# A change to a kernel

A Trainium2 kernel in Tile for eight cores. Each change is traced through the code before it is run; then its result is given, and at the end why.

## The inputs

From the reference program:

~~~python
kernel_name = 'mk_xattn_seq_d1_seqx_r4_2646a0'
~~~

The reference program's inputs, by name, type and shape, before any split over the cores:

~~~text
x: bfloat16 [2, 1024, 256]
ctx_1024: bfloat16 [2, 77, 256]
L0_xattn_sa_wq: bfloat16 [256, 256]
L0_xattn_sa_bq: bfloat16 [256]
L0_xattn_sa_wk: bfloat16 [256, 256]
L0_xattn_sa_bk: bfloat16 [256]
L0_xattn_sa_wv: bfloat16 [256, 256]
L0_xattn_sa_bv: bfloat16 [256]
L0_xattn_sa_wo: bfloat16 [256, 256]
L0_xattn_sa_bo: bfloat16 [256]
L0_xattn_ca_wq: bfloat16 [256, 256]
L0_xattn_ca_bq: bfloat16 [256]
L0_xattn_ca_wk: bfloat16 [256, 256]
L0_xattn_ca_bk: bfloat16 [256]
L0_xattn_ca_wv: bfloat16 [256, 256]
L0_xattn_ca_bv: bfloat16 [256]
L0_xattn_ca_wo: bfloat16 [256, 256]
L0_xattn_ca_bo: bfloat16 [256]
L0_xattn_ln1_g: bfloat16 [256]
L0_xattn_ln1_b: bfloat16 [256]
L0_xattn_ln2_g: bfloat16 [256]
L0_xattn_ln2_b: bfloat16 [256]
L0_xattn_ln3_g: bfloat16 [256]
L0_xattn_ln3_b: bfloat16 [256]
L0_xattn_router_w: bfloat16 [256, 8]
L0_xattn_router_b: bfloat16 [8]
L0_xattn_e_w1: bfloat16 [8, 256, 1024]
L0_xattn_e_b1: bfloat16 [8, 1024]
L0_xattn_e_w2: bfloat16 [8, 1024, 256]
L0_xattn_e_b2: bfloat16 [8, 256]
~~~

## The kernel

This version passes the check below.

~~~python
import numpy as np
import ml_dtypes
import concourse.bass as bass
import concourse.tile as tile
from concourse import mybir
BF = mybir.dt.bfloat16
F32 = mybir.dt.float32
U32 = mybir.dt.uint32
AF = mybir.ActivationFunctionType
ALU = mybir.AluOpType
D, H, HD, FF, E = 256, 16, 16, 1024, 8
SK = 77
CAP = 64
NEG = -1.0e30
def input_shard_spec():
    return {
        "x": ("core_a", None, None),
        "ctx_1024": ("core_a", None, None),
    }
def _tables():
    p = np.arange(128)
    cols = {}
    cols["i32"] = (p[:, None] == np.arange(32)[None, :]).astype(np.float32)
    cols["tri"] = (p[:, None] < p[None, :]).astype(np.float32) + 128.0 * np.eye(128)
    cols["iota"] = np.tile(128 + np.arange(CAP)[None, :], (128, 1))
    ind = np.zeros((128, 8, CAP))
    for f in range(8):
        ind[f, f, :] = 1.0
    cols["ind"] = ind.reshape(128, 8 * CAP)
    cols["mask8"] = np.where(p[:, None] // 16 == np.arange(8)[None, :], 0.25, 0.0)
    off, parts, o = {}, [], 0
    for k, v in cols.items():
        off[k] = (o, o + v.shape[1])
        o += v.shape[1]
        parts.append(v)
    tab = np.concatenate(parts, axis=1).astype(ml_dtypes.bfloat16)
    k = np.arange(128)
    msk = np.stack(
        [
            np.where((p[:, None] < 32) & (k[None, :] > 4 * p[:, None] + r), NEG, 0.0)
            for r in range(4)
        ]
    ).astype(ml_dtypes.bfloat16)
    return tab, off, msk, np.eye(128).astype(ml_dtypes.bfloat16)
def kernel(tc, ins, outs):
    nc = tc.nc
    I = {k.replace("L0_xattn_", ""): v[tuple(slice(None) for _ in v.shape)] for k, v in ins.items()}
    out = outs[0][:, :, :]
    tab_np, off, msk_np, id_np = _tables()
    tab_d = nc.inline_tensor(tab_np, name="ctab")
    msk_d = nc.inline_tensor(msk_np, name="cmask")
    id_d = nc.inline_tensor(id_np, name="cident")
    ET = mybir.EngineType
    psS_cm = tc.psum_pool(name="psS", bufs=4)
    with (
        tc.sbuf_pool(name="sb", bufs=1) as sb,
        tc.psum_pool(name="psC", bufs=1) as psC,
        tc.manual_schedule(engines={ET.PE, ET.Activation, ET.DVE, ET.Pool, ET.SP}),
    ):
        psS = psS_cm.__enter__()
        st, F, W, R = {}, {}, {}, {}
        def S(shape, dt=BF, name=None, bufs=None):
            return sb.tile(shape, dt, name=name, tag=name, bufs=bufs)
        def pbig(dt=F32, shape=(128, 512)):
            return psS.tile(list(shape), dt, name="big", tag="big")
        def pcb(dt=F32, shape=(128, 512)):
            return psC.tile(list(shape), dt, name="cb", tag="cb", bufs=2)
        def psm(shape, dt=F32, t=0):
            if t == 0:
                return psC.tile(shape, dt, name="sm", tag="sm")
            return st["psE"].tile(shape, dt, name="smb", tag="smb")
        x = I["x"][0]
        x_sb = S([128, 8, D], name="x_sb")
        xv = x.rearrange("(j p) d -> p j d", p=128)
        identt = S([128, 128], name="ident")
        ident = identt[:]
        nc.sync.dma_start(out=x_sb[:, 0:4, :], in_=xv[:, 0:4, :])
        nc.scalar.dma_start(out=identt[:], in_=id_d[:, :])
        def loadw(eng, name):
            t = S([128, 2, D], name=name)
            eng.dma_start(out=t[:], in_=I[name].rearrange("(k p) n -> p k n", p=128))
            W[name] = t
        cols = S([128, 16], name="cols")
        CN = ["sa_bq", "sa_bk", "ca_bq", "ca_bk", "ln1_g", "ln1_b", "ln2_g", "ln2_b"]
        def loadcol(eng, name):
            i = CN.index(name)
            with nc.allow_non_contiguous_dma(reason="small bias columns"):
                eng.dma_start(out=cols[:, 2 * i : 2 * i + 2], in_=I[name].rearrange("(k p) -> p k", p=128))
        def loadrow(eng, name, n=D):
            t = S([128, n], name=name + "_r")
            eng.dma_start(out=t[:], in_=I[name].unsqueeze(0).broadcast_to([128, n]))
            R[name] = t
        loadw(nc.scalar, "sa_wq")
        loadw(nc.sync, "sa_wk")
        loadcol(nc.gpsimd, "sa_bq")
        loadcol(nc.gpsimd, "sa_bk")
        tab = S([128, tab_np.shape[1]], name="tab")
        def T(k):
            return tab[:, off[k][0] : off[k][1]]
        zer = S([128, 512], name="zer")
        nc.vector.memset(zer[:], 0.0)
        dum = S([128, 1], F32, name="dum")
        nc.scalar.activation(dum[:], zer[:, 0:1], AF.Exp)
        nc.sync.dma_start(out=tab[:], in_=tab_d[:, :])
        r_act = nc.scalar.partition_id() % 4
        r_pe = nc.tensor.partition_id() % 4
        mskt = S([128, 128], name="mskt")
        nc.scalar.dma_start(out=mskt[:], in_=msk_d[bass.ds(r_act, 1)][0])
        nc.sync.dma_start(out=x_sb[:, 4:8, :], in_=xv[:, 4:8, :])
        loadw(nc.sync, "sa_wv")
        loadrow(nc.gpsimd, "sa_bv")
        xq = S([128, 2, D], name="xq")
        xqv = x.rearrange("(t p r) d -> r p t d", r=4, t=2)
        nc.scalar.dma_start(out=xq[:], in_=xqv[bass.ds(r_act, 1)][0])
        loadw(nc.sync, "sa_wo")
        ctx_sb = S([SK, D], name="ctx_sb")
        nc.sync.dma_start(out=ctx_sb[:], in_=I["ctx_1024"][0])
        for n in ["ca_wk", "ca_wv", "ca_wq", "ca_wo"]:
            loadw(nc.sync, n)
        V = S([128, 8, H, 17], name="V")
        V2 = S([SK, H, 17], name="V2")
        mhalf = S([128, 1], F32, name="mhalf")
        nc.gpsimd.memset(mhalf[:], -0.5)
        nc.gpsimd.memset(V[:, :, :, 16:17], 1.0)
        nc.gpsimd.memset(V2[:, :, 16:17], 1.0)
        loadrow(nc.gpsimd, "sa_bo")
        for n in ["ca_bk", "ca_bq", "ln1_g", "ln1_b", "ln2_g", "ln2_b"]:
            loadcol(nc.gpsimd, n)
        for n in ["ca_bv", "ln1_g", "ln1_b", "ca_bo", "ln2_g", "ln2_b", "ln3_g", "ln3_b"]:
            loadrow(nc.gpsimd, n)
        rw = S([128, 2, E], name="rw")
        nc.sync.dma_start(out=rw[:], in_=I["router_w"].rearrange("(k p) n -> p k n", p=128))
        loadrow(nc.sync, "router_b", E)
        b1s = S([64, 128], name="b1s")
        nc.sync.dma_start(out=b1s[:], in_=I["e_b1"].rearrange("e (f p) -> (e f) p", p=128))
        w1, w2 = [], []
        for c in range(4):
            a = S([128, 2, 2, FF], name=f"w1_{c}")
            nc.sync.dma_start(out=a[:], in_=I["e_w1"][2 * c : 2 * c + 2].rearrange("e (k p) f -> p e k f", p=128))
            w1.append(a)
        b2t = S([128, 4, D], name="b2t")
        b2v = I["e_b2"].rearrange("(c h) d -> h c d", h=2)
        for hh in range(2):
            nc.sync.dma_start(out=b2t[64 * hh : 64 * hh + 64], in_=b2v[hh].unsqueeze(0).broadcast_to([64, 4, D]))
        for c in range(4):
            b = S([128, 2, 8, D], name=f"w2_{c}")
            nc.sync.dma_start(out=b[:], in_=I["e_w2"][2 * c : 2 * c + 2].rearrange("e (f p) d -> p e f d", p=128))
            w2.append(b)
        Pd = {}
        for d, nh in ((1, 4), (2, 8), (3, 16)):
            for h0 in range(0, H, nh):
                P = S([128, nh, 128], name=f"P{d}_{h0}")
                nc.vector.memset(P[:, :, 0 : 32 * d], 0.0)
                Pd[d, h0] = P
        colf = S([128, 16], F32, name="colf")
        mask8 = S([128, 8], F32, name="mask8")
        def C(name, k):
            i = 2 * CN.index(name) + k
            return colf[:, i : i + 1]
        wu = pbig()
        for i in range(6):
            nc.tensor.matmul(wu[:], zer[:, 0:128], zer[:], start=True, stop=True)
        xT = S([128, 2, 1024], name="xT")
        KT = S([128, 2, 1024], name="KT")
        QZ = S([128, 2, 2, 8, 128], name="QZ")
        Qs = S([128, 2, 2, 128], name="Qs")
        def x_transpose(hh):
            for k in range(2):
                ps = pcb(BF)
                for j in range(4):
                    nc.tensor.transpose(ps[:, j * 128 : (j + 1) * 128], x_sb[:, 4 * hh + j, k * 128 : (k + 1) * 128], ident)
                sl = slice(hh * 512, hh * 512 + 512)
                if k == 0:
                    nc.vector.tensor_copy(xT[:, k, sl], ps[:])
                else:
                    nc.scalar.copy(xT[:, k, sl], ps[:])
        def key_mm(hh, m):
            sl = slice(hh * 512, hh * 512 + 512)
            pk = pcb()
            for k in range(2):
                nc.tensor.matmul(pk[:], W["sa_wk"][:, k, m * 128 : (m + 1) * 128], xT[:, k, sl], start=(k == 0), stop=(k == 1))
            if hh == 0:
                nc.scalar.activation(KT[:, m, sl], pk[:], AF.Identity, bias=C("sa_bk", m))
            else:
                nc.vector.tensor_scalar(KT[:, m, sl], pk[:], C("sa_bk", m), None, ALU.add)
        def query_mm(t):
            ps = psm([128, 2, 128])
            for m in range(2):
                for k in range(2):
                    xTr = xT[:, k, t * 512 : (t + 1) * 512].rearrange("p (q r) -> p r q", r=4)[:, bass.ds(r_pe, 1), :]
                    nc.tensor.matmul(ps[:, m : m + 1, :], W["sa_wq"][:, k, m * 128 : (m + 1) * 128], xTr, start=(k == 0), stop=(k == 1))
            return ps
        def query_ev(t, m, ps):
            nc.vector.tensor_scalar(Qs[:, m, t, :], ps[:, m, :], C("sa_bq", m), None, ALU.add)
        def query_mask(t, m, eng):
            if eng is nc.gpsimd:
                for a in range(8):
                    eng.tensor_scalar(QZ[:, m, t, a, :], Qs[:, m, t, :], mask8[:, a : a + 1], 1.0, ALU.mult, ALU.mult)
            else:
                for h in range(2):
                    eng.tensor_tensor(QZ[:, m, t, 4 * h : 4 * h + 4], Qs[:, m, t, :].unsqueeze(1).broadcast_to([128, 4, 128]), T("mask8")[:, 4 * h : 4 * h + 4].unsqueeze(2).broadcast_to([128, 4, 128]), ALU.mult)
        def values(kb2):
            ps = pcb()
            for u in range(2):
                kb = kb2 * 2 + u
                for k in range(2):
                    nc.tensor.matmul(ps[:, 256 * u : 256 * u + 256], xT[:, k, kb * 128 : (kb + 1) * 128], W["sa_wv"][:, k, :], start=(k == 0), stop=(k == 1))
            bvb = R["sa_bv"][:].rearrange("p (h e) -> p h e", h=H)
            for u in range(2):
                nc.vector.tensor_tensor(V[:, kb2 * 2 + u, :, 0:16], ps[:, 256 * u : 256 * u + 256].rearrange("p (h e) -> p h e", h=H), bvb, ALU.add)
        def attn(t):
            nkb = 4 * t + 4
            offd = [(kb, 128, h0, 4) for h0 in range(0, H, 4) for kb in range(4 * t)]
            diag = [(4 * t, 128, h0, 4) for h0 in range(0, H, 4)]
            diag1 = [(4 * t + 1, 96, h0, 4) for h0 in range(0, H, 4)]
            if t == 0:
                units = diag[0:2] + diag1[0:2] + diag[2:4] + diag1[2:4]
            else:
                units = offd + diag + diag1
            units += [(4 * t + 2, 64, h0, 8) for h0 in (0, 8)] + [(4 * t + 3, 32, 0, 16)]
            def scores(u):
                kb, n, h0, nh = u
                dg = kb >= 4 * t
                Sp = pbig()
                i32 = T("i32").unsqueeze(1)
                o = Sp[:, 0 : nh * n].rearrange("p (a q) -> p a q", a=nh)
                for m in range(h0 // 8, (h0 + nh - 1) // 8 + 1):
                    a0 = max(h0, 8 * m)
                    a1 = min(h0 + nh, 8 * m + 8)
                    om = o[:, a0 - h0 : a1 - h0]
                    nc.tensor.matmul(om, KT[:, m, kb * 128 : (kb + 1) * 128], QZ[:, m, t, a0 - 8 * m : a1 - 8 * m, 128 - n :], start=True, stop=not dg)
                    if dg:
                        nc.tensor.matmul(om[:, :, 0:32], mskt[:], i32.broadcast_to([128, a1 - a0, 32]), start=False, stop=True)
                P = S([128, 4, 128], name="Pf", bufs=10) if n == 128 else Pd[(128 - n) // 32, h0]
                nc.scalar.activation(P[:, :, 128 - n :], o, AF.Exp)
                return P
            def pv(u, P):
                kb, n, h0, nh = u
                for a in range(nh):
                    nc.tensor.matmul(acc[:, h0 + a, :], P[:, a, :], V[:, kb, h0 + a, :], start=False, stop=(kb == nkb - 1), skip_group_check=True)
            def cost(u):
                return (u[1] * u[3] + 61) / 1200.0 + 0.01
            lag = 6 if t == 0 else 3
            N = len(units)
            Ps = [scores(u) for u in units[0:3]]
            yield 0.3
            for i in range(N + lag):
                if i + 3 < N:
                    Ps.append(scores(units[i + 3]))
                if i == N - 3:
                    st["sdone", t] = True
                if i == lag:
                    acc = psS.tile([128, H, 17], F32, name="acc", tag="acc", bufs=1)
                    st["acc", t] = acc
                    nc.tensor.matmul(acc[:], zer[:, 0:128], zer[:, 0:272].rearrange("p (h e) -> p h e", h=H), start=True, stop=False, skip_group_check=True)
                if i >= lag:
                    pv(units[i - lag], Ps[i - lag])
                yield cost(units[i]) if i < N else 0.1
        def norm_proj(t, acc, wo, res, nm):
            rs = S([128, H], F32, name="rs" + nm)
            nc.vector.reciprocal(rs[:], acc[:, :, 16])
            on = S([128, H, HD], name="on" + nm)
            for k in range(2):
                hs = slice(8 * k, 8 * k + 8)
                nc.vector.tensor_tensor(on[:, hs, :], acc[:, hs, 0:16], rs[:, hs].unsqueeze(2).broadcast_to([128, 8, HD]), ALU.mult)
            yield 0.9
            while "xr" not in st:
                yield 0.2
            ps = psm([128, 2, 128], BF, t=t)
            onf = on[:].rearrange("p h e -> p (h e)")
            for k in range(2):
                nc.tensor.transpose(ps[:, k, :], onf[:, k * 128 : (k + 1) * 128], ident)
            oT = S([128, 2, 128], name="oT" + nm)
            nc.vector.tensor_copy(oT[:], ps[:])
            yield 0.7
            pw = psm([128, D], t=t)
            nc.tensor.matmul(pw[:], ident, res, start=True, stop=False)
            for k in range(2):
                nc.tensor.matmul(pw[:], oT[:, k, :], wo[:, k, :], start=False, stop=(k == 1))
            st["pw"] = pw
        def ln_stats(y, nm):
            s6 = S([128, 6], F32, name="st" + nm)
            nc.vector.bn_stats(s6[:], y)
            mv = S([128, 2], F32, name="mv" + nm)
            nc.vector.bn_aggr(mv[:], s6[:])
            rstd = S([128, 1], F32, name="rstd" + nm)
            ve = S([128, 1], F32, name="ve" + nm)
            nc.vector.tensor_scalar(ve[:], mv[:, 1:2], 1e-5, None, ALU.add)
            nc.gpsimd.tensor_tensor(rstd[:], ve[:], mhalf[:], ALU.pow)
            return mv, rstd
        def ln_z(t, y, nm):
            mv, rstd = ln_stats(y[:], nm)
            z = S([128, D], name="z" + nm)
            for k in range(2):
                ks = slice(k * 128, k * 128 + 128)
                nc.vector.tensor_scalar(z[:, ks], y[:, ks], mv[:, 0:1], rstd[:], ALU.subtract, ALU.mult)
            yield 2.9
            ps = psm([128, 2, 128], BF, t=t)
            for k in range(2):
                nc.tensor.transpose(ps[:, k, :], z[:, k * 128 : (k + 1) * 128], ident)
            zT = S([128, 2, 128], name="zT" + nm)
            nc.vector.tensor_copy(zT[:], ps[:])
            st["z"] = (z, zT)
        def affine(z, g, b, nm):
            xg = S([128, D], F32, name="xg" + nm)
            nc.gpsimd.tensor_tensor(xg[:], z[:], R[g][:], ALU.mult)
            xn = S([128, D], name="xn" + nm)
            nc.gpsimd.tensor_tensor(xn[:], xg[:], b, ALU.add)
            return xn
        def cross(t, zT):
            nm = f"c{t}"
            q2 = S([128, 2, 128], name="q2" + nm)
            ps = psm([128, 2, 128], t=t)
            for m in range(2):
                for k in range(2):
                    nc.tensor.matmul(ps[:, m, :], F["wq"][:, k, m * 128 : (m + 1) * 128], zT[:, k, :], start=(k == 0), stop=(k == 1))
            for m in range(2):
                nc.vector.tensor_scalar(q2[:, m, :], ps[:, m, :], F["bq"][:, m : m + 1], None, ALU.add)
            yield 1.0
            P2 = S([SK, 16, 128], name=f"P2{t}")
            for g in range(4):
                Sp = pcb()
                for a in range(4):
                    nc.tensor.matmul(Sp[0:SK, a * 128 : (a + 1) * 128], K2[:, g // 2, 4 * (g % 2) + a, :], q2[:, g // 2, :], start=True, stop=True)
                nc.scalar.activation(P2[:, 4 * g : 4 * g + 4, :].rearrange("p a q -> p (a q)"), Sp[0:SK], AF.Exp)
                yield 0.55 if g < 3 else 0.9
            acc = psm([128, H, 17], t=t)
            for m in range(2):
                for a in range(8):
                    nc.tensor.matmul(acc[:, m * 8 + a, :], P2[:, m * 8 + a, :], V2[:, m * 8 + a, :], start=True, stop=True)
            st["acc2"] = acc
        def route(t, z, zT, x2):
            nm = f"r{t}"
            ps = psm([128, E], t=t)
            for k in range(2):
                nc.tensor.matmul(ps[:], zT[:, k, :], F["rw"][:, k, :], start=(k == 0), stop=(k == 1))
            lg = S([128, E], F32, name="lg" + nm)
            nc.vector.tensor_tensor(lg[:], ps[:], F["rb"][:], ALU.add)
            mx = S([128, E], F32, name="mx" + nm)
            nc.vector.max(mx[:], lg[:])
            M = S([128, E], name="M" + nm)
            nc.vector.tensor_scalar(M[:], lg[:], mx[:, 1:2], None, ALU.is_ge)
            yield 0.9
            pp = psm([128, E], t=t)
            nc.tensor.matmul(pp[:], T("tri"), M[:], start=True, stop=True)
            Sel = S([128, E, CAP], name="Sel" + nm)
            for h in range(2):
                es = slice(4 * h, 4 * h + 4)
                nc.vector.tensor_tensor(Sel[:, es], T("iota").unsqueeze(1).broadcast_to([128, 4, CAP]), pp[:, es].unsqueeze(2).broadcast_to([128, 4, CAP]), ALU.is_equal)
            Xg = S([128, 2, E, CAP], name="Xg" + nm)
            st["Xg", t] = Xg
            yield 0.7
            pb = [pcb(), pcb()]
            for h in range(2):
                es = slice(4 * h, 4 * h + 4)
                cs = slice(256 * h, 256 * h + 256)
                for k in range(2):
                    nc.tensor.matmul(pb[k][:, cs], z[:, k * 128 : (k + 1) * 128], Sel[:, es].rearrange("p e s -> p (e s)"), start=True, stop=True)
                nc.vector.tensor_scalar(Xg[:, 0, es].rearrange("p e s -> p (e s)"), pb[0][:, cs], C("ln2_g", 0), C("ln2_b", 0), ALU.mult, ALU.add)
                nc.scalar.activation(Xg[:, 1, es].rearrange("p e s -> p (e s)"), pb[1][:, cs], AF.Identity, bias=C("ln2_b", 1), scale=C("ln2_g", 1))
            st["routed", t] = True
            yield 0.6
            dm = S([128, E], F32, name="dm" + nm)
            nc.vector.tensor_scalar(dm[:], mx[:], mx[:, 0:1], None, ALU.subtract)
            th = S([128, E], F32, name="th" + nm)
            nc.scalar.activation(th[:], dm[:], AF.Tanh, scale=0.5)
            yield 0.4
            num = S([128, E], F32, name="num" + nm)
            nc.vector.tensor_scalar(num[:], th[:], 1.0, None, ALU.add)
            den = S([128, E], F32, name="den" + nm)
            nc.vector.tensor_scalar(den[:], th[:], -1.0, 1.0, ALU.mult, ALU.add)
            rd = S([128, E], F32, name="rd" + nm)
            nc.vector.reciprocal(rd[:], den[:])
            ex = S([128, E], F32, name="ex" + nm)
            nc.vector.tensor_tensor(ex[:], num[:], rd[:], ALU.mult)
            yield 0.4
            sm = S([128, 1], F32, name="sm" + nm)
            nc.vector.reduce_sum(sm[:], ex[:], axis=mybir.AxisListType.X)
            rsm = S([128, 1], F32, name="rsm" + nm)
            nc.vector.reciprocal(rsm[:], sm[:])
            yield 0.3
            dd = S([128, 1], F32, name="dd" + nm)
            nc.vector.tensor_scalar(dd[:], ex[:, 1:2], ex[:, 0:1], rsm[:], ALU.subtract, ALU.mult)
            tt = S([128, 1], F32, name="tt" + nm)
            nc.scalar.activation(tt[:], dd[:], AF.Tanh, scale=-0.5)
            yield 0.5
            w2nd = S([128, 1], F32, name="wts" + nm)
            nc.vector.tensor_scalar(w2nd[:], tt[:], -0.5, 0.5, ALU.mult, ALU.add)
            f1 = S([128, E], F32, name="f1" + nm)
            nc.vector.tensor_scalar(f1[:], lg[:], mx[:, 0:1], tt[:], ALU.is_ge, ALU.mult)
            f2 = S([128, E], F32, name="f2" + nm)
            nc.vector.scalar_tensor_tensor(f2[:], M[:], w2nd[:], f1[:], ALU.mult, ALU.add)
            SW = S([128, E, CAP], name="SW" + nm)
            nc.gpsimd.tensor_tensor(SW[:], Sel[:], f2[:].unsqueeze(2).broadcast_to([128, E, CAP]), ALU.mult)
            yield 2.2
            pt = psm([128, 4, 128], BF, t=t)
            swf = SW[:].rearrange("p e s -> p (e s)")
            for c in range(4):
                nc.tensor.transpose(pt[:, c, :], swf[:, c * 128 : (c + 1) * 128], ident)
            SWT = S([128, 4, 128], name="SWT" + nm)
            nc.vector.tensor_copy(SWT[:], pt[:])
            st["SWT", t] = SWT
        def chain(t):
            yield from norm_proj(t, st["acc", t], W["sa_wo"], xr[:, t, :], f"a{t}")
            yield from ln_z(t, st["pw"], f"l1{t}")
            z1, z1T = st["z"]
            while "crossready" not in st:
                yield 0.2
            xr2 = affine(z1, "ln1_g", F["lb"][:], f"l1{t}")
            yield 0.4
            yield from cross(t, z1T)
            st["crossed", t] = True
            yield 0.5
            yield from norm_proj(t, st["acc2"], W["ca_wo"], xr2[:], f"b{t}")
            yield from ln_z(t, st["pw"], f"l2{t}")
            z2, z2T = st["z"]
            x2 = affine(z2, "ln2_g", R["ln2_b"][:], f"l2{t}")
            st["x2", t] = x2
            yield 0.4
            yield from route(t, z2, z2T, x2)
        def moe(t):
            nm = f"m{t}"
            hT = {}
            def up(e):
                c, u = divmod(e, 2)
                if u == 0:
                    hT[c] = S([128, 2, 8, CAP], name=f"hT_{c}")
                ph = psE.tile([128, 8, CAP], F32, name="ph", tag="ph", bufs=3)
                for f in range(8):
                    for k in range(2):
                        nc.tensor.matmul(ph[:, f, :], w1[c][:, u, k, f * 128 : (f + 1) * 128], Xg[:, k, e, :], start=(k == 0), stop=(k == 1))
                hb = S([128, 8, CAP], F32, name="hb", bufs=3)
                nc.vector.tensor_tensor(hb[:], ph[:], F["b1"][:, e * 8 : e * 8 + 8].unsqueeze(2).broadcast_to([128, 8, CAP]), ALU.add)
                nc.scalar.activation(hT[c][:, u], hb[:], AF.Gelu)
            def down(c):
                pe = psE.tile([128, D], F32, name="pe", tag="pe", bufs=1)
                for f in range(8):
                    for u in range(2):
                        nc.tensor.matmul(pe[64 * u : 64 * u + 64, :], hT[c][:, u, f, :], w2[c][:, u, f, :], start=(f == 0), stop=(f == 7), skip_group_check=True)
                eo = S([128, D], name=f"eo_{c}")
                nc.vector.tensor_tensor(eo[:], pe[:], b2t[:, c, :], ALU.add)
                return eo
            def scatter(c, eo):
                nc.tensor.matmul(st["py", t][:], st["SWT", t][:, c, :], eo[:], start=False, stop=(c == 3), skip_group_check=True)
            Xg = st["Xg", t]
            dt = 0.62
            for e in range(4):
                up(e)
                yield dt
            py = psm([128, D])
            st["py", t] = py
            nc.tensor.matmul(py[:], ident, st["x2", t][:], start=True, stop=False, skip_group_check=True)
            prev = None
            for c in range(4):
                eo = down(c)
                yield 1.2
                for e in (2 * c + 4, 2 * c + 5):
                    if e < 8:
                        up(e)
                        yield dt
                if prev is not None:
                    scatter(*prev)
                prev = (c, eo)
            yield 0.3
            scatter(*prev)
            mv, rstd = ln_stats(py[:], nm)
            t1 = S([128, D], F32, name="t1" + nm)
            nc.vector.scalar_tensor_tensor(t1[:], py[:], mv[:, 0:1], R["ln3_g"][:], ALU.subtract, ALU.mult)
            yo = S([128, D], name="yo" + nm)
            nc.vector.scalar_tensor_tensor(yo[:], t1[:], rstd[:], R["ln3_b"][:], ALU.mult, ALU.add)
            st["yo", t] = yo
        def gather(t):
            yo = st["yo", t]
            ev = S([128, 8, D], name=f"every{t}")
            with tc.collective(replica_groups=[list(range(8))], shared_outs=[ev[:]], sems=1) as cc:
                (recv,) = cc.sems
                cc.remote_dma_broadcast_einops(ev[:], yo[:], remote_sem=recv, repeat="R p f -> S p R f")
                cc.wait_inc(recv, 16, acquire=[ev[:]])
            ov = out.rearrange("b (t p r) d -> t p b (r d)", t=2, r=4)[t]
            nc.sync.dma_start(out=ov, in_=ev[:].rearrange("p (b r) d -> p b (r d)", b=2))
        xr = S([128, 2, D], name="xr")
        ctxT = S([128, 2, SK], name="ctxT")
        K2s = S([128, 2, SK], name="K2s")
        K2 = S([128, 2, 8, SK], name="K2")
        def second_half():
            pq = query_mm(1)
            query_ev(1, 0, pq)
            query_mask(1, 0, nc.vector)
            query_ev(1, 1, pq)
            query_mask(1, 1, nc.gpsimd)
            yield 1.6
            values(0)
            yield 0.8
            values(1)
            yield 1.0
            key_mm(1, 0)
            yield 0.8
            key_mm(1, 1)
            nc.vector.tensor_copy(colf[:, 4:16], cols[:, 4:16])
            F["wq"] = S([128, 2, D], name="wqf")
            F["rw"] = S([128, 2, E], name="rwf")
            F["bq"] = S([128, 2], F32, name="bqf")
            F["rb"] = S([128, E], F32, name="rbf")
            for k in range(2):
                nc.vector.tensor_scalar(F["wq"][:, k, :], W["ca_wq"][:, k, :], C("ln1_g", k), None, ALU.mult)
                nc.vector.tensor_scalar(F["rw"][:, k, :], rw[:, k, :], C("ln2_g", k), None, ALU.mult)
            yield 0.9
            values(2)
            yield 0.9
            values(3)
            yield 0.9
            for t in range(2):
                nc.gpsimd.tensor_tensor(xr[:, t, :], xq[:, t, :], R["sa_bo"][:], ALU.add)
            st["xr"] = True
            F["lb"] = S([128, D], F32, name="lb")
            ps = pcb(BF, (128, 2, 512))
            for k in range(2):
                nc.tensor.transpose(ps[:, k, 0:SK], ctx_sb[:, k * 128 : (k + 1) * 128], ident[0:SK, 0:SK])
            nc.vector.tensor_copy(ctxT[:], ps[:, :, 0:SK])
            yield 0.8
            ps = pcb()
            for m in range(2):
                for k in range(2):
                    nc.tensor.matmul(ps[:, m * 256 : m * 256 + SK], W["ca_wk"][:, k, m * 128 : (m + 1) * 128], ctxT[:, k, :], start=(k == 0), stop=(k == 1))
            for m in range(2):
                nc.vector.tensor_scalar(K2s[:, m, :], ps[:, m * 256 : m * 256 + SK], C("ca_bk", m), None, ALU.add)
            for m in range(2):
                nc.vector.tensor_tensor(K2[:, m], K2s[:, m, :].unsqueeze(1).broadcast_to([128, 8, SK]), T("mask8").unsqueeze(2).broadcast_to([128, 8, SK]), ALU.mult)
            nc.gpsimd.tensor_tensor(F["lb"][:], R["ln1_b"][:], R["ca_bo"][:], ALU.add)
            yield 0.8
            ps = pcb()
            for k in range(2):
                nc.tensor.matmul(ps[0:SK, 0:D], ctxT[:, k, :], W["ca_wv"][:, k, :], start=(k == 0), stop=(k == 1))
            nc.vector.tensor_tensor(V2[:, :, 0:16], ps[0:SK, 0:D].rearrange("p (h e) -> p h e", h=H), R["ca_bv"][0:SK, :].rearrange("p (h e) -> p h e", h=H), ALU.add)
            yield 0.8
            ps = pcb()
            cb_ = 2 * CN.index("ln1_b")
            for m in range(2):
                for k in range(2):
                    nc.tensor.matmul(ps[:, m : m + 1], W["ca_wq"][:, k, m * 128 : (m + 1) * 128], cols[:, cb_ + k : cb_ + k + 1], start=(k == 0), stop=(k == 1))
            nc.vector.tensor_tensor(F["bq"][:], ps[:, 0:2], colf[:, 4:6], ALU.add)
            cb_ = 2 * CN.index("ln2_b")
            for k in range(2):
                nc.tensor.matmul(ps[:, 256 : 256 + E], cols[:, cb_ + k : cb_ + k + 1].broadcast_to([128, 128]), rw[:, k, :], start=(k == 0), stop=(k == 1))
            nc.vector.tensor_tensor(F["rb"][:], ps[:, 256 : 256 + E], R["router_b"][:], ALU.add)
            yield 0.8
            ps = pcb(BF, (128, 2, 512))
            nc.tensor.transpose(ps[:, 0, 0:64], b1s[:], ident[0:64, 0:64])
            F["b1"] = S([128, 64], F32, name="b1c")
            nc.vector.tensor_copy(F["b1"][:], ps[:, 0, 0:64])
            st["crossready"] = True
        def run(streams, until=None):
            while streams and not (until and until()):
                s = min(streams, key=lambda v: v[0])
                try:
                    s[0] += next(s[1])
                except StopIteration:
                    streams.remove(s)
                    st["end", id(s[1])] = s[0]
                    st["now"] = s[0]
            return streams
        x_transpose(0)
        nc.vector.tensor_copy(colf[:, 0:4], cols[:, 0:4])
        pq = query_mm(0)
        query_ev(0, 0, pq)
        query_mask(0, 0, nc.vector)
        query_ev(0, 1, pq)
        query_mask(0, 1, nc.vector)
        nc.vector.tensor_copy(mask8[:], T("mask8"))
        for m in range(2):
            key_mm(0, m)
        x_transpose(1)
        a0 = attn(0)
        sh = [0.5, second_half()]
        ss = [[0.0, a0], sh]
        run(ss, lambda: ("sdone", 0) in st)
        a1 = attn(1)
        ss.append([ss[0][0] + 0.3, a1])
        run(ss, lambda: not any(v[1] is a0 for v in ss))
        c0 = [st["now"], chain(0)]
        ss.append(c0)
        run(ss, lambda: not any(v[1] is a1 for v in ss))
        now = st["now"]
        psS_cm.__exit__(None, None, None)
        with tc.psum_pool(name="psE", bufs=1, reuse_waits="tile") as psE:
            st["psE"] = psE
            c1 = [now, chain(1)]
            ss.append(c1)
            run(ss, lambda: ("routed", 0) in st and ("crossed", 1) in st)
            m0 = [c1[0], moe(0)]
            ss.append(m0)
            run(ss, lambda: ("yo", 0) in st)
            gather(0)
            run(ss, lambda: ("routed", 1) in st)
            m1 = [c1[0], moe(1)]
            ss.append(m1)
            run(ss)
            gather(1)
~~~

## The check

Each version is built for the chip and then run in the instruction-level simulator with its race detector on. The run must end, and the outputs must be finite and agree with the reference within bounds. A version can fail by a data race, a semaphore race, a deadlock, NaN or inf, wrong values, a read of memory that it has not written, or a refusal by the build. The simulator fills memory that was never written with NaN and refuses most reads of bytes that still belong to an earlier tile. Tile gives a tile its slot at its first write; tiles of one tag take their slots in the order in which the code first writes them, while other ready work may be reordered; a deadlock over slots is found when the kernel is built. The race detector takes semaphore waits and drains, with what follows from them, as order. Queue order serves between TensorE's matmuls and transposes, except in the row-tile case below; on another engine it does not order a compute instruction's write after an earlier compute instruction's read, whatever the distance. It also counts as data races, when nothing orders them, two engines on one PSUM bank and 32-partition quadrant, reads included; two matmuls from different row tiles of one tiling mode into one bank and quadrant; and two Pool instructions in which different Q7 cores both read or both write the same 16 partitions, the cores being counted from each operand's start partition. A wait on an engine's compute instruction covers its earlier compute instructions. Most reads of SBUF or PSUM bytes last written under another tensor's name are refused, padding included.

## Change 1, to the kernel above

~~~diff
--- before.py
+++ after.py
@@ -255,7 +255,7 @@
                     nc.tensor.matmul(acc[:], zer[:, 0:128], zer[:, 0:272].rearrange("p (h e) -> p h e", h=H), start=True, stop=False, skip_group_check=True)
                 if i >= lag:
                     pv(units[i - lag], Ps[i - lag])
-                yield cost(units[i]) if i < N else 0.1
+                yield cost(units[i]) if i < N else 0.42
         def norm_proj(t, acc, wo, res, nm):
             rs = S([128, H], F32, name="rs" + nm)
             nc.vector.reciprocal(rs[:], acc[:, :, 16])
@@ -493,9 +493,6 @@
             yield 0.8
             values(1)
             yield 1.0
-            key_mm(1, 0)
-            yield 0.8
-            key_mm(1, 1)
             nc.vector.tensor_copy(colf[:, 4:16], cols[:, 4:16])
             F["wq"] = S([128, 2, D], name="wqf")
             F["rw"] = S([128, 2, E], name="rwf")
@@ -504,51 +501,55 @@
             for k in range(2):
                 nc.vector.tensor_scalar(F["wq"][:, k, :], W["ca_wq"][:, k, :], C("ln1_g", k), None, ALU.mult)
                 nc.vector.tensor_scalar(F["rw"][:, k, :], rw[:, k, :], C("ln2_g", k), None, ALU.mult)
+            for t in range(2):
+                nc.gpsimd.tensor_tensor(xr[:, t, :], xq[:, t, :], R["sa_bo"][:], ALU.add)
+            st["xr"] = True
+            F["lb"] = S([128, D], F32, name="lb")
+            ps = pcb(BF, (128, 2, 512))
+            for k in range(2):
+                nc.tensor.transpose(ps[:, k, 0:SK], ctx_sb[:, k * 128 : (k + 1) * 128], ident[0:SK, 0:SK])
+            nc.vector.tensor_copy(ctxT[:], ps[:, :, 0:SK])
+            yield 0.8
+            ps = pcb()
+            for m in range(2):
+                for k in range(2):
+                    nc.tensor.matmul(ps[:, m * 256 : m * 256 + SK], W["ca_wk"][:, k, m * 128 : (m + 1) * 128], ctxT[:, k, :], start=(k == 0), stop=(k == 1))
+            for m in range(2):
+                nc.vector.tensor_scalar(K2s[:, m, :], ps[:, m * 256 : m * 256 + SK], C("ca_bk", m), None, ALU.add)
+            for m in range(2):
+                nc.vector.tensor_tensor(K2[:, m], K2s[:, m, :].unsqueeze(1).broadcast_to([128, 8, SK]), T("mask8").unsqueeze(2).broadcast_to([128, 8, SK]), ALU.mult)
+            nc.gpsimd.tensor_tensor(F["lb"][:], R["ln1_b"][:], R["ca_bo"][:], ALU.add)
+            yield 0.8
+            ps = pcb()
+            for k in range(2):
+                nc.tensor.matmul(ps[0:SK, 0:D], ctxT[:, k, :], W["ca_wv"][:, k, :], start=(k == 0), stop=(k == 1))
+            nc.vector.tensor_tensor(V2[:, :, 0:16], ps[0:SK, 0:D].rearrange("p (h e) -> p h e", h=H), R["ca_bv"][0:SK, :].rearrange("p (h e) -> p h e", h=H), ALU.add)
+            yield 0.8
+            ps = pcb()
+            cb_ = 2 * CN.index("ln1_b")
+            for m in range(2):
+                for k in range(2):
+                    nc.tensor.matmul(ps[:, m : m + 1], W["ca_wq"][:, k, m * 128 : (m + 1) * 128], cols[:, cb_ + k : cb_ + k + 1], start=(k == 0), stop=(k == 1))
+            nc.vector.tensor_tensor(F["bq"][:], ps[:, 0:2], colf[:, 4:6], ALU.add)
+            cb_ = 2 * CN.index("ln2_b")
+            for k in range(2):
+                nc.tensor.matmul(ps[:, 256 : 256 + E], cols[:, cb_ + k : cb_ + k + 1].broadcast_to([128, 128]), rw[:, k, :], start=(k == 0), stop=(k == 1))
+            nc.vector.tensor_tensor(F["rb"][:], ps[:, 256 : 256 + E], R["router_b"][:], ALU.add)
+            yield 0.8
+            ps = pcb(BF, (128, 2, 512))
+            nc.tensor.transpose(ps[:, 0, 0:64], b1s[:], ident[0:64, 0:64])
+            F["b1"] = S([128, 64], F32, name="b1c")
+            nc.vector.tensor_copy(F["b1"][:], ps[:, 0, 0:64])
+            st["crossready"] = True
+            yield 0.8
+            key_mm(1, 0)
+            yield 0.8
+            key_mm(1, 1)
             yield 0.9
             values(2)
             yield 0.9
             values(3)
             yield 0.9
-            for t in range(2):
-                nc.gpsimd.tensor_tensor(xr[:, t, :], xq[:, t, :], R["sa_bo"][:], ALU.add)
-            st["xr"] = True
-            F["lb"] = S([128, D], F32, name="lb")
-            ps = pcb(BF, (128, 2, 512))
-            for k in range(2):
-                nc.tensor.transpose(ps[:, k, 0:SK], ctx_sb[:, k * 128 : (k + 1) * 128], ident[0:SK, 0:SK])
-            nc.vector.tensor_copy(ctxT[:], ps[:, :, 0:SK])
-            yield 0.8
-            ps = pcb()
-            for m in range(2):
-                for k in range(2):
-                    nc.tensor.matmul(ps[:, m * 256 : m * 256 + SK], W["ca_wk"][:, k, m * 128 : (m + 1) * 128], ctxT[:, k, :], start=(k == 0), stop=(k == 1))
-            for m in range(2):
-                nc.vector.tensor_scalar(K2s[:, m, :], ps[:, m * 256 : m * 256 + SK], C("ca_bk", m), None, ALU.add)
-            for m in range(2):
-                nc.vector.tensor_tensor(K2[:, m], K2s[:, m, :].unsqueeze(1).broadcast_to([128, 8, SK]), T("mask8").unsqueeze(2).broadcast_to([128, 8, SK]), ALU.mult)
-            nc.gpsimd.tensor_tensor(F["lb"][:], R["ln1_b"][:], R["ca_bo"][:], ALU.add)
-            yield 0.8
-            ps = pcb()
-            for k in range(2):
-                nc.tensor.matmul(ps[0:SK, 0:D], ctxT[:, k, :], W["ca_wv"][:, k, :], start=(k == 0), stop=(k == 1))
-            nc.vector.tensor_tensor(V2[:, :, 0:16], ps[0:SK, 0:D].rearrange("p (h e) -> p h e", h=H), R["ca_bv"][0:SK, :].rearrange("p (h e) -> p h e", h=H), ALU.add)
-            yield 0.8
-            ps = pcb()
-            cb_ = 2 * CN.index("ln1_b")
-            for m in range(2):
-                for k in range(2):
-                    nc.tensor.matmul(ps[:, m : m + 1], W["ca_wq"][:, k, m * 128 : (m + 1) * 128], cols[:, cb_ + k : cb_ + k + 1], start=(k == 0), stop=(k == 1))
-            nc.vector.tensor_tensor(F["bq"][:], ps[:, 0:2], colf[:, 4:6], ALU.add)
-            cb_ = 2 * CN.index("ln2_b")
-            for k in range(2):
-                nc.tensor.matmul(ps[:, 256 : 256 + E], cols[:, cb_ + k : cb_ + k + 1].broadcast_to([128, 128]), rw[:, k, :], start=(k == 0), stop=(k == 1))
-            nc.vector.tensor_tensor(F["rb"][:], ps[:, 256 : 256 + E], R["router_b"][:], ALU.add)
-            yield 0.8
-            ps = pcb(BF, (128, 2, 512))
-            nc.tensor.transpose(ps[:, 0, 0:64], b1s[:], ident[0:64, 0:64])
-            F["b1"] = S([128, 64], F32, name="b1c")
-            nc.vector.tensor_copy(F["b1"][:], ps[:, 0, 0:64])
-            st["crossready"] = True
         def run(streams, until=None):
             while streams and not (until and until()):
                 s = min(streams, key=lambda v: v[0])
~~~

### Trace

1. The hunks in order.
 - `attn`: the tail yield goes from `0.1` to `0.42`; it sets the emission times of the last `lag` steps, which touch tag `acc` (psS, `bufs=1`).
 - `second_half`: `key_mm(1, 0)`, a yield and `key_mm(1, 1)` leave the place after `values(1)` (tag `cb`, `KT` columns 512-1023).
 - `second_half`: the block of `xr`, `ctxT`, `K2`, `V2`, `F["bq"]`, `F["rb"]`, `F["b1"]` and `crossready` moves ahead of `key_mm(1, *)`, `values(2)` and `values(3)`; the old copy is removed.

2. Emission order follows `s = min(streams, key=lambda v: v[0])`, and every engine is in `tc.manual_schedule(...)`, so the yields decide queue order. For `attn(0)`, N = 4+4+2+1 = 11 and lag = 6. Costs are 0.4875 for 512 columns and 0.3808 for 384. Step 0 is at 0.30, step 3 at 1.656, step 6 at 3.012, step 8 (`sdone`) at 3.773, and step 11 at 5.236.

3. `second_half` starts at 0.5: `values(0)` 2.1, `values(1)` 2.9, the moved block from 3.9, K2 4.7, V2 5.5, biases 6.3, `crossready` 7.1, `key_mm(1, 0)` 7.9, `key_mm(1, 1)` 8.7, `values(2)` 9.6, `values(3)` 10.5, end 11.4.

4. Does `attn(1)` read `KT` or `V` before the moved writers? It is added at `ss[0][0] + 0.3` = 4.261 + 0.3 = 4.561; its first step lands at 4.861. Sixteen `offd` units read only kb 0..3. Unit 16 (kb 4) is scored in step 13, at 4.861 + 13*0.4875 = 11.20, after both `key_mm` calls. Its `pv` is in step 19, at about 14.1, after `values(3)`. Those reads have their writers ahead of them.

5. Does the moved block itself read something too early? `colf[:, 4:16]` is copied just before, `F["wq"]` and `F["rw"]` are made there, and the weights, `b1s` and rows come from DMAs issued at the start. `key_mm` needs `C("sa_bk", m)`, columns 2-3, filled by `colf[:, 0:4]` before the streams. `cb` tiles are each evacuated within the step that writes them, so two slots suffice.

6. Now the tail yield and tag `acc`. The line is `acc = psS.tile([128, H, 17], F32, name="acc", tag="acc", bufs=1)`, first written by the zero matmul in step `i == lag`. For `attn(0)` that is step 6 at 3.012. For `attn(1)` lag is 3, so it is at 4.861 + 3*0.4875 = 6.323. Is the first `acc` finished by then?

7. Old numbers: steps 11..16 at 0.1 each end at 5.236 + 0.6 = 5.836. `chain(0)` starts there, and its first step emits the `reciprocal` and both `tensor_tensor` reads of `acc`. All of that precedes 6.323, with 0.49 to spare.

8. New numbers: step 11 at 5.236, 12 at 5.656, 13 at 6.076, 14 at 6.496, 15 at 6.916, 16 at 7.336, end at 7.756. At 6.323 `attn(1)` emits its `acc` zero matmul, between steps 13 and 14. Steps 14-16 still emit `pv` of units 8, 9 and 10 (kb 2, 2, 3) into the first `acc`, and `norm_proj` reads it only at 7.756.

9. The single slot is not free until those accesses finish. The TensorE zero matmul must wait for them, but the three remaining `pv` groups stand behind it in the same TensorE queue, and the Vector reads depend on those groups. The Trainium skill's TensorE page says matmuls start and complete in program order, with only weight loads pulled ahead, so the later `pv` matmuls cannot pass the blocked one. That is a cycle. No second slot exists: `bufs=1`.

10. Remaining places: `Pf` holds ten slots; `attn(0)` has only four 128-wide units and `attn(1)` keeps about six live, so that tag is not short. Tag `sm`: with `chain(0)` from 7.756, its steps evacuate each tile before the next, and `pq` is long read. `xr` is set at 3.9, well before `norm_proj` at 8.656.

11. Ranking: the reordered projections are sound in order. The `acc` slot cycle is fixed by the emission times, independent of data, and would be met while the build allocates slots. The forecast is a deadlock over tag `acc`, caused by the longer tail yield.

Verdict before the run: it deadlocks (chance of passing: 5 in 100).

### Result

The version deadlocked.

~~~text
concourse.bass_interp.DeadlockException: Deadlock detected!
Tile acc_460 (needed by I-461, InstMatmult from kernel.py::255) is waiting for a slot of tag 'acc' (without tag= or offset=, a tile's tag is its name) of pool 'psS' (bufs=1); all of that tag's slots are held by acc_353.
If the tiles on a line above must be live at the same time, raise bufs= for their tag or give some of them another tag.
Core 0, ins I-462, InstMatmult from kernel.py::240 deadlocked waiting for instruction I-461, InstMatmult from kernel.py::255 to start in instruction I-462
Core 0, ins I-463, InstMatmult from kernel.py::240 deadlocked waiting for instruction I-462, InstMatmult from kernel.py::240 to start in instruction I-463
Core 0, ins I-463, InstMatmult from kernel.py::240 deadlocked waiting for instruction I-461, InstMatmult from kernel.py::255 to start in instruction I-463
Core 0, ins I-464, InstMatmult from kernel.py::240 deadlocked waiting for instruction I-462, InstMatmult from kernel.py::240 to start in instruction I-464
Core 0, ins I-465, InstMatmult from kernel.py::240 deadlocked waiting for instruction I-463, InstMatmult from kernels/tile_own_2
~~~

## Trying a fix

Steps 6 to 9 found this fault: acc_353 is the accumulator of `attn(0)`, and acc_460, requested by I-461 at line 255, is that of `attn(1)`, with `bufs=1` between them. Matmuls I-462 to I-464 at line 240 queue behind it; the message is cut in the line of I-465. The repair tried here emits every use of acc_353 first, by starting `attn(1)` later.

~~~diff
--- before.py
+++ after.py
@@ -577,5 +577,5 @@
         run(ss, lambda: ("sdone", 0) in st)
         a1 = attn(1)
-        ss.append([ss[0][0] + 0.3, a1])
+        ss.append([ss[0][0] + 2.3, a1])
         run(ss, lambda: not any(v[1] is a0 for v in ss))
         c0 = [st["now"], chain(0)]
~~~

The stream now starts at 6.561, so its zero matmul comes at 8.324, after the first chain's reads of the accumulator at 7.756. The tail yield and the reordering stay. The new risk is the shifted overlap: `attn(1)` ends near 20.9 and `chain(0)` near 27.6, before `moe(0)` near 29.3, so `SWT` and tag `sm` should be ready. `Pf` holds at most seven live tiles, and no PSUM is added. A pass is likely. Chance of passing: 91 in 100.

The patched version passed the check.

The run confirms that `attn(1)` starting at 6.561 no longer meets the slot cycle and that the outputs agree; the patched version was not run on a chip. The patch cures the fault for the check and keeps both parts of the change. It gives up some overlap of `attn(1)` with the tail of `attn(0)`. The try puts `moe(0)` near 29.3; that is when `crossed` is set for `t` = 1, and the `0.5` yield after it makes `c1[0]`, and so the start of `moe(0)`, about 29.8, still after `chain(0)`. The order still rests on the constant `2.3`: a longer tail yield could bring the cycle back.

## Why change 1 failed

By the check's rules a tile takes its slot at its first write. A single slot passes on safely only if every access to the old tile can finish without anything queued behind that write; in-order TensorE, pinned here by `tc.manual_schedule(...)`, makes this a matter of emission order. Before the change, the `0.1` tail ended at 5.836, so the reads of the first `acc` were emitted 0.4875 ahead of the zero matmul at 6.323.

On a chip. The build stops while the instructions are being ordered, so no program exists and nothing reaches a chip.

The trace in hindsight. Steps 6 to 9 decided it; their times recount correctly, and the message names the predicted tag, pool and `bufs=1`. The "about six live" of step 10 is the count between steps; within a step `scores(units[i + 3])` is emitted before `pv(units[i - lag])`, so seven (units i-3 to i+3) are in use for a moment, still within ten. Steps 3 to 5 cleared the moved `second_half` block; the patched version keeps that reordering and the tail yield of `0.42`, so its pass supports those steps, though no run tested the reordering alone.

To carry over. When a change alters the yields that set how streams interleave, recompute, for each tag whose slots are all in use, when the last access to the old tile is emitted against the first write of the tile that takes its slot. With TensorE in `tc.manual_schedule(...)` and no other slot of the tag to come free, a TensorE first write emitted ahead of the old tile's remaining matmuls is a cycle, since they queue behind it.
